# A change to a kernel

A Trainium2 kernel in Tile for eight cores. Each change is traced through the code before it is run; then its result is given, and at the end why.

## The inputs

From the reference program:

~~~python
kernel_name = 'mk_adaln_d2_jaxref_r8_ca90e5'
~~~

The reference program's inputs, by name, type and shape, before any split over the cores:

~~~text
L0_attn_hidden_states: bfloat16 [8, 256, 128]
L0_attn_Wq: bfloat16 [128, 128]
L0_attn_bq: bfloat16 [128]
L0_attn_Wv: bfloat16 [128, 128]
L0_attn_bv: bfloat16 [128]
L0_attn_anomaly_matrix: bfloat16 [128, 128]
L0_ffn_router_w: bfloat16 [128, 8]
L0_ffn_router_b: bfloat16 [8]
L0_ffn_sw1: bfloat16 [128, 256]
L0_ffn_sb1: bfloat16 [256]
L0_ffn_sw2: bfloat16 [256, 128]
L0_ffn_sb2: bfloat16 [128]
L0_ffn_rw1: bfloat16 [8, 128, 256]
L0_ffn_rb1: bfloat16 [8, 256]
L0_ffn_rw2: bfloat16 [8, 256, 128]
L0_ffn_rb2: bfloat16 [8, 128]
L0_c: bfloat16 [8, 128]
L0_wmod: bfloat16 [128, 768]
L1_attn_Wq: bfloat16 [128, 128]
L1_attn_bq: bfloat16 [128]
L1_attn_Wk: bfloat16 [128, 128]
L1_attn_bk: bfloat16 [128]
L1_attn_Wv: bfloat16 [128, 128]
L1_attn_bv: bfloat16 [128]
L1_attn_temperature: bfloat16 [16, 1, 1]
L1_ffn_gate_w: bfloat16 [8, 128]
L1_ffn_w_gate: bfloat16 [8, 128, 176]
L1_ffn_w_up: bfloat16 [8, 128, 176]
L1_ffn_w_down: bfloat16 [8, 176, 128]
L1_ffn_sw_gate: bfloat16 [128, 176]
L1_ffn_sw_up: bfloat16 [128, 176]
L1_ffn_sw_down: bfloat16 [176, 128]
L1_ffn_shared_gate_w: bfloat16 [1, 128]
L1_c: bfloat16 [8, 128]
L1_wmod: bfloat16 [128, 768]
~~~

## The kernel

This version passes the check below.

~~~python
import ml_dtypes
import numpy as np
import concourse.tile as tile
from concourse import mybir
F32 = mybir.dt.float32
F16 = mybir.dt.float16
BF16 = mybir.dt.bfloat16
AF = mybir.ActivationFunctionType
ALU = mybir.AluOpType
AX = mybir.AxisListType
CORES = ("core_a", "core_b", "hbm")
def input_shard_spec():
    return {
        "L0_attn_hidden_states": (CORES, None, None),
        "L0_c": (CORES, None),
        "L1_c": (CORES, None),
    }
def kernel(tc: tile.TileContext, ins: dict, outs: list) -> None:
    nc = tc.nc
    V, T, G, SP = nc.vector, nc.tensor, nc.gpsimd, nc.sync
    out = outs[0]
    cst = np.zeros((128, 132), np.float32)
    cst[:, :128] = np.eye(128)
    for j in range(4):
        cst[:, 128 + j] = ((np.arange(128) % 32) // 8 == j).astype(np.float32)
    cb = np.zeros((128, 256), np.float32)
    cb[:, :128] = np.eye(128)
    cb[:16, 128:256] = (np.arange(128)[None, :] // 8 == np.arange(16)[:, None]).astype(np.float32)
    cb_d = nc.inline_tensor(cb.astype(ml_dtypes.bfloat16), name="cb")
    s9 = np.repeat(np.eye(9), 128, axis=1)
    s9_d = nc.inline_tensor(s9.astype(ml_dtypes.bfloat16), name="s9")
    cst_d = nc.inline_tensor(cst, name="cst")
    with tc.sbuf_pool(name="sb", bufs=1) as sb, tc.sbuf_pool(name="wk", bufs=3) as wk, tc.psum_pool(
        name="ps", bufs=2
    ) as ps:
        def A(shape, dt=F32):
            return ps.tile(shape, dt, tag="a", name="a", bufs=4)
        def B(shape, dt=F32):
            return ps.tile(shape, dt, tag="b", name="b", bufs=3)
        class ActQueue:
            def __init__(self, eng):
                self.eng, self.cur, self.since = eng, None, []
            def table(self, name):
                ld = self.eng.preload_act_table_set(name)
                for p in self.since:
                    tc.add_manual_dep(
                        ld.ins,
                        p.name,
                        mybir.DependencyInfo(mybir.DependencyClass.NoSync, mybir.DependencyReason.DATA),
                        reason="table",
                    )
                self.cur, self.since = ld.ins, [ld.ins]
            def _do(self, f, *a, after=None, **k):
                with tc.issue_after(after.ins if after is not None else self.cur):
                    r = f(*a, **k)
                self.since.append(r.ins)
                return r
            def activation(self, *a, **k):
                return self._do(self.eng.activation, *a, **k)
            def copy(self, *a, **k):
                return self._do(self.eng.copy, *a, **k)
            def mul(self, *a, **k):
                return self._do(self.eng.mul, *a, **k)
        S = ActQueue(nc.scalar)
        S.table("natural_log_exp_and_others")
        def load(name, shape, src, eng=SP, dt=BF16):
            t = sb.tile(shape, dt, name=name)
            eng.dma_start(out=t[:], in_=src)
            return t
        def col(ap):
            return ap.rearrange("(p o) -> p o", o=1)
        def row(ap):
            return ap.rearrange("(o p) -> o p", o=1)
        x_sb = load("x_sb", [128, 2, 128], ins["L0_attn_hidden_states"][0].rearrange("(p j) d -> p j d", j=2))
        c0 = load("c0", [128, 1], ins["L0_c"][:, :].rearrange("o p -> p o"))
        wm0 = load("wm0", [128, 768], ins["L0_wmod"][:, :])
        cs = load("cs", [128, 132], cst_d[:, :], dt=F32)
        ident = cs[:, 0:128]
        am0 = load("am0", [128, 128], ins["L0_attn_anomaly_matrix"][:, :])
        wq0 = load("wq0", [128, 128], ins["L0_attn_Wq"][:, :])
        cbt = load("cbt", [128, 256], cb_d[:, :])
        identb = cbt[:, 0:128]
        c1 = load("c1", [128, 1], ins["L1_c"][:, :].rearrange("o p -> p o"))
        wv0 = load("wv0", [128, 128], ins["L0_attn_Wv"][:, :])
        w1 = sb.tile([128, 9, 256], BF16, name="w1")
        w2 = sb.tile([128, 9, 2, 128], BF16, name="w2")
        SP.dma_start(out=w1[:, 8, :], in_=ins["L0_ffn_sw1"][:, :])
        SP.dma_start(out=w1[:, 0:8, :], in_=ins["L0_ffn_rw1"][:, :, :].rearrange("e d h -> d e h"))
        SP.dma_start(out=w2[:, 8, :, :], in_=ins["L0_ffn_sw2"][:, :].rearrange("(p c) d -> p c d", c=2))
        SP.dma_start(out=w2[:, 0:8, :, :], in_=ins["L0_ffn_rw2"][:, :, :].rearrange("e (p c) d -> p e c d", c=2))
        wm1 = load("wm1", [128, 768], ins["L1_wmod"][:, :])
        wqkv = sb.tile([128, 384], BF16, name="wqkv")
        for i, n in enumerate(("k", "v", "q")):
            SP.dma_start(out=wqkv[:, i * 128 : (i + 1) * 128], in_=ins["L1_attn_W" + n][:, :])
        wg = sb.tile([128, 9, 176], BF16, name="wg")
        wu = sb.tile([128, 9, 176], BF16, name="wu")
        wd = sb.tile([88, 9, 2, 128], BF16, name="wd")
        SP.dma_start(out=wg[:, 0:8, :], in_=ins["L1_ffn_w_gate"][:, :, :].rearrange("e d h -> d e h"))
        SP.dma_start(out=wg[:, 8, :], in_=ins["L1_ffn_sw_gate"][:, :])
        SP.dma_start(out=wu[:, 0:8, :], in_=ins["L1_ffn_w_up"][:, :, :].rearrange("e d h -> d e h"))
        SP.dma_start(out=wu[:, 8, :], in_=ins["L1_ffn_sw_up"][:, :])
        SP.dma_start(out=wd[:, 0:8, :, :], in_=ins["L1_ffn_w_down"][:, :, :].rearrange("e (p c) d -> p e c d", c=2))
        SP.dma_start(out=wd[:, 8, :, :], in_=ins["L1_ffn_sw_down"][:, :].rearrange("(p c) d -> p c d", c=2))
        sel9 = load("sel9", [9, 9, 128], s9_d[:, :].rearrange("e (a b) -> e a b", a=9))
        bq0 = load("bq0", [128, 1], col(ins["L0_attn_bq"][:]), G)
        bv0 = load("bv0", [1, 128], row(ins["L0_attn_bv"][:]), G)
        rwr = load("rwr", [128, 8], ins["L0_ffn_router_w"][:, :], G)
        rbr = load("rbr", [1, 8], row(ins["L0_ffn_router_b"][:]), G)
        rows = sb.tile([9, 3, 128], BF16, name="rows")
        rb1 = rows[:, 0:2, :].rearrange("e a b -> e (a b)")
        G.dma_start(out=rb1[0:8, :], in_=ins["L0_ffn_rb1"][:, :])
        G.dma_start(out=rb1[8:9, :], in_=row(ins["L0_ffn_sb1"][:]))
        G.dma_start(out=rows[0:8, 2, :], in_=ins["L1_ffn_gate_w"][:, :])
        G.dma_start(out=rows[8:9, 2, :], in_=ins["L1_ffn_shared_gate_w"][:, :])
        b2 = sb.tile([9, 128], BF16, name="b2")
        G.dma_start(out=b2[0:8, :], in_=ins["L0_ffn_rb2"][:, :])
        G.dma_start(out=b2[8:9, :], in_=row(ins["L0_ffn_sb2"][:]))
        temp = load("temp", [16, 1], ins["L1_attn_temperature"][:, 0, :], G)
        brow = sb.tile([1, 384], BF16, name="brow")
        for i, n in enumerate(("k", "v", "q")):
            G.dma_start(out=brow[:, i * 128 : (i + 1) * 128], in_=row(ins["L1_attn_b" + n][:]))
        eps = sb.tile([128, 3], F32, name="eps")
        V.memset(eps[:, 2:3], 1e-9)
        V.memset(eps[:, 0:1], 1e-5)
        V.memset(eps[:, 1:2], 1e-18)
        onesb = sb.tile([128, 256], BF16, name="onesb")
        V.memset(onesb[:], 1.0)
        o01 = sb.tile([128, 2, 2], F32, name="o01")
        V.memset(o01[:, :, 0], 0.0)
        V.memset(o01[:, :, 1], 1.0)
        ones32 = sb.tile([128, 128], F32, name="ones32")
        V.memset(ones32[:], 1.0)
        wps = ps.tile([128, 256], F32, tag="w", name="w", bufs=1)
        def warm(n, after=None):
            def go():
                for _ in range(n):
                    T.matmul(wps[:], onesb[:, 0:128], onesb[:], start=True, stop=True)
            if after is None:
                go()
            else:
                with tc.issue_after(after.ins):
                    go()
        warm(15)
        def silu_col(c, nm, after=None):
            e = sb.tile([128, 1], F32, name="sl" + nm)
            S.activation(e[:], c[:], AF.Exp, scale=-1.0, after=after)
            V.tensor_scalar(e[:], e[:], 1.0, None, op0=ALU.add)
            V.reciprocal(e[:], e[:])
            V.tensor_tensor(e[:], e[:], c[:], op=ALU.mult)
            return e
        def hilo_col(e, nm):
            hc = sb.tile([128, 2], BF16, name="hc" + nm)
            V.tensor_copy(hc[:, 0:1], e[:])
            t = V.tensor_tensor(hc[:, 1:2], e[:], hc[:, 0:1], op=ALU.subtract)
            return hc, t
        def mod_cols(wm, hl, nm):
            mc = B([128, 2, 2])
            for i, k in enumerate((0, 1, 3, 4)):
                for t in range(2):
                    T.matmul(mc[:, i // 2, i % 2 : i % 2 + 1], wm[:, k * 128 : (k + 1) * 128], hl[:, t : t + 1], start=t == 0, stop=t == 1)
            m = sb.tile([128, 2, 2], F32, name="mc" + nm)
            V.tensor_tensor(m[:], mc[:], o01[:], op=ALU.add)
            return m
        def gate_rows(wm, hl):
            mb = B([128, 2, 128])
            for i, k in enumerate((2, 5)):
                for t in range(2):
                    T.matmul(mb[:, i, :], hl[:, t, :], wm[:, k * 128 : (k + 1) * 128], start=t == 0, stop=t == 1)
            return mb
        def ln_T(x, nm, table=None, split=True):
            st = wk.tile([128, 2, 6], F32, name="ln_st")
            mv = sb.tile([128, 2, 2], F32, name="mv" + nm)
            rs = sb.tile([128, 2], F32, name="rs" + nm)
            for j in range(2):
                V.bn_stats(st[:, j, :], x[:, j, :])
            for j in range(2):
                V.bn_aggr(mv[:, j, :], st[:, j, :])
            S.activation(rs[:], mv[:, :, 1], AF.Ln, bias=eps[:, 0:1])
            S.activation(rs[:], rs[:], AF.Exp, scale=-0.5)
            if table:
                S.table(table)
            xn = sb.tile([128, 2, 128], F32, name="xn" + nm)
            tp = [B([128, 128]) for _ in range(2)] if split else [B([128, 256])]
            for j in range(2):
                V.tensor_scalar(xn[:, j, :], x[:, j, :], mv[:, j, 0:1], rs[:, j : j + 1], op0=ALU.subtract, op1=ALU.mult)
                t = T.transpose(tp[j][:] if split else tp[0][:, j * 128 : (j + 1) * 128], xn[:, j, :], ident)
            warm(5, t)
            return tp if split else tp[0]
        isq = float(1.0 / np.sqrt(128.0))
        st0 = sb.tile([128, 2, 6], F32, name="st0")
        mv0 = sb.tile([128, 2, 2], F32, name="mva")
        rs0 = sb.tile([128, 2], F32, name="rsa")
        for j in range(2):
            V.bn_stats(st0[:, j, :], x_sb[:, j, :])
        sl0 = silu_col(c0, "0")
        for j in range(2):
            V.bn_aggr(mv0[:, j, :], st0[:, j, :])
        hc0, last_hc = hilo_col(sl0, "0")
        S.activation(rs0[:], mv0[:, :, 1], AF.Ln, bias=eps[:, 0:1])
        S.activation(rs0[:], rs0[:], AF.Exp, scale=-0.5)
        mc0 = mod_cols(wm0, hc0, "0")
        xn = sb.tile([128, 2, 128], F32, name="xna")
        tp = [B([128, 128]) for _ in range(2)]
        for j in range(2):
            with tc.issue_after(last_hc.ins):
                V.tensor_scalar(xn[:, j, :], x_sb[:, j, :], mv0[:, j, 0:1], rs0[:, j : j + 1], op0=ALU.subtract, op1=ALU.mult)
            T.transpose(tp[j][:], xn[:, j, :], ident)
        bps = A([128, 128])
        T.matmul(bps[:], am0[:], wq0[:], start=True, stop=True)
        hT = sb.tile([128, 256], F32, name="hT")
        sq = sb.tile([128, 256], F32, name="sq")
        for j in range(2):
            o, q = slice(j * 128, j * 128 + 128), slice(128 - j * 128, 256 - j * 128)
            last_h = V.tensor_scalar(hT[:, o], tp[j][:], mc0[:, 0, 1:2], mc0[:, 0, 0:1], op0=ALU.mult, op1=ALU.add)
            S.activation(sq[:, q], tp[1 - j][:], AF.Square, scale=mc0[:, 0, 1:2], bias=mc0[:, 0, 0:1])
        ssb = A([128, 256])
        for j in (1, 0):
            T.matmul(ssb[:, j * 128 : j * 128 + 128], ones32[:], sq[:, j * 128 : j * 128 + 128], start=True, stop=True)
        bhl = sb.tile([128, 2, 128], BF16, name="bhl")
        S.copy(bhl[:, 0, :], bps[:])
        last_b = V.tensor_tensor(bhl[:, 1, :], bps[:], bhl[:, 0, :], op=ALU.subtract)
        gps = A([128, 129])
        for t in range(2):
            T.matmul(gps[:, 0:128], wq0[:], bhl[:, t, :], start=t == 0, stop=t == 1)
        for t in range(2):
            tm = T.matmul(gps[:, 128:129], bhl[:, t, :], bq0[:], start=t == 0, stop=t == 1)
        warm(3, tm)
        nb = sb.tile([128, 256], F32, name="nb")
        S.activation(nb[:], ssb[:], AF.Ln, bias=eps[:, 1:2])
        S.activation(nb[:], nb[:], AF.Exp, scale=0.5)
        gsb = sb.tile([128, 129], F32, name="gsb")
        V.tensor_scalar(gsb[:], gps[:], isq, None, op0=ALU.mult)
        rb = sb.tile([128, 256], F32, name="rb")
        S.activation(rb[:], nb[:], AF.Ln, bias=eps[:, 2:3])
        last_rb = S.activation(rb[:], rb[:], AF.Exp, scale=-1.0)
        yps = A([128, 256])
        t = T.matmul(yps[:], gsb[:, 0:128], hT[:], start=True, stop=True)
        warm(12, t)
        hl0 = sb.tile([128, 2, 128], BF16, name="hl0")
        with tc.issue_after(last_b.ins):
            V.tensor_scalar(hl0[:, 0, :], ones32[:], sl0[:, 0:1], None, op0=ALU.mult)
            V.scalar_tensor_tensor(hl0[:, 1, :], ones32[:], sl0[:, 0:1], hl0[:, 0, :], op0=ALU.mult, op1=ALU.subtract)
        mb = gate_rows(wm0, hl0)
        ng = sb.tile([128, 256], F32, name="ng")
        V.tensor_scalar(ng[:], nb[:], 1e-9, gsb[:, 128:129], op0=ALU.add, op1=ALU.mult)
        yT = sb.tile([128, 256], F32, name="yT")
        V.tensor_tensor(yT[:], yps[:], ng[:], op=ALU.add)
        sT = sb.tile([128, 256], F32, name="sT")
        last_s = V.tensor_tensor(sT[:], hT[:], rb[:], op=ALU.mult)
        gt0 = sb.tile([128, 2, 128], F32, name="gt0")
        gg0 = sb.tile([128, 2, 128], F32, name="gg0")
        with tc.issue_after(last_s.ins):
            V.tensor_scalar(gt0[:], mb[:], 0.0, 0.5, op0=ALU.is_ge, op1=ALU.subtract)
        scp = [A([128, 256]) for _ in range(2)]
        for i in range(2):
            t = T.matmul(scp[i][:], yT[:, i * 128 : (i + 1) * 128], sT[:], start=True, stop=True)
        nrm = sb.tile([128, 2], F32, name="nrm")
        rbc = sb.tile([128, 2], F32, name="rbc")
        ssc = B([128, 2])
        for j in range(2):
            T.matmul(ssc[:, j : j + 1], sq[:, j * 128 : (j + 1) * 128], ones32[:, 0:1], start=True, stop=True)
        S.activation(nrm[:], ssc[:], AF.Ln, bias=eps[:, 1:2], after=last_rb)
        S.activation(nrm[:], nrm[:], AF.Exp, scale=0.5)
        S.activation(rbc[:], nrm[:], AF.Ln, bias=eps[:, 2:3])
        S.activation(rbc[:], rbc[:], AF.Exp, scale=-1.0)
        identh = sb.tile([128, 128], F16, name="identh")
        wvT = sb.tile([128, 128], F32, name="wvT")
        wvp = B([128, 128], BF16)
        T.transpose(wvp[:], wv0[:], identb)
        with tc.issue_after(last_b.ins):
            V.tensor_copy(identh[:], identb)
            V.tensor_copy(wvT[:], wvp[:])
        P0 = sb.tile([128, 2, 256], F16, name="P0")
        z0 = sb.tile([128, 2], F32, name="z0")
        m0 = sb.tile([128, 2], F32, name="m0")
        ptp = [A([128, 2, 128], F16) for _ in range(2)]
        PT = sb.tile([128, 2, 256], F16, name="PT")
        vps = B([128, 2, 128])
        v0 = sb.tile([128, 2, 128], F16, name="v0")
        for j in range(2):
            T.matmul(vps[:, j, :], sT[:, j * 128 : (j + 1) * 128], wvT[:], start=True, stop=False)
            t = T.matmul(vps[:, j, :], onesb[0:1, 0:128], bv0[:], start=False, stop=True)
        warm(1, t)
        last_m = last_s
        for i in range(2):
            with tc.issue_after(last_m.ins):
                V.tensor_reduce(out=m0[:, i : i + 1], in_=scp[i][:], op=ALU.max, axis=AX.X, negate=True)
            last_m = V.tensor_tensor(m0[:, i : i + 1], m0[:, i : i + 1], rbc[:, i : i + 1], op=ALU.mult)
            last_pc = S.activation(P0[:, i, :], scp[i][:], AF.Exp, bias=m0[:, i : i + 1], scale=rbc[:, i : i + 1], accum_out=z0[:, i : i + 1])
            for k in range(2):
                t = T.transpose(ptp[i][:, k, :], P0[:, i, k * 128 : (k + 1) * 128], identh[:])
        with tc.issue_after(last_m.ins):
            V.scalar_tensor_tensor(gg0[:], mb[:], 4.0, gt0[:], op0=ALU.mult, op1=ALU.mult)
            V.scalar_tensor_tensor(gg0[:], gg0[:], 0.5, gt0[:], op0=ALU.max, op1=ALU.mult)
            V.tensor_tensor(v0[:], vps[:], gg0[:, 0:1, :].to_broadcast([128, 2, 128]), op=ALU.mult)
        rz = sb.tile([128, 2], F32, name="rz")
        x1 = sb.tile([128, 2, 128], F32, name="x1")
        for i in range(2):
            V.reciprocal(rz[:, i : i + 1], z0[:, i : i + 1])
        for i in range(2):
            last_p = V.tensor_copy(PT[:, :, i * 128 : (i + 1) * 128], ptp[i][:])
            V.tensor_tensor(rz[:, i : i + 1], rz[:, i : i + 1], nrm[:, i : i + 1], op=ALU.mult)
            cps = B([128, 128])
            for k in range(2):
                last_ctx = t = T.matmul(cps[:], PT[:, k, i * 128 : (i + 1) * 128], v0[:, k, :], start=k == 0, stop=k == 1)
            last_x1 = V.scalar_tensor_tensor(x1[:, i, :], cps[:], rz[:, i : i + 1], x_sb[:, i, :], op0=ALU.mult, op1=ALU.add)
        warm(10, t)
        rtp = A([128, 3, 10], BF16)
        with tc.issue_after(last_ctx.ins):
            for c in range(2):
                T.transpose(rtp[:, c, 0:9], rb1[:, c::2], identb[0:9, 0:9])
            T.transpose(rtp[:, 2, 0:9], rows[:, 2, :], identb[0:9, 0:9])
        w2g = sb.tile([128, 18, 128], F16, name="w2g")
        b2g = sb.tile([9, 128], F32, name="b2g")
        for lo, hi in ((0, 4), (16, 18), (4, 10), (10, 16)):
            G.tensor_tensor(
                w2g[:, lo:hi, :],
                w2[:].rearrange("p e c d -> p (e c) d")[:, lo:hi, :],
                gg0[:, 1:2, :].to_broadcast([128, hi - lo, 128]),
                op=ALU.mult,
            )
            if lo == 16:
                G.tensor_tensor(b2g[:], b2[:], gg0[0:9, 1, :], op=ALU.mult)
        def route(l, nm, renorm):
            mx = sb.tile([128, 2, 8], F32, name="mx" + nm)
            for j in range(2):
                V.max(out=mx[:, j, :], in_=l[:, j, 0:8])
            l8 = l[:, :, 0:8]
            d = sb.tile([128, 2, 8], F32, name="d" + nm)
            V.tensor_tensor(d[:], l8, mx[:, :, 0:1].to_broadcast([128, 2, 8]), op=ALU.subtract)
            S.activation(d[:], d[:], AF.Tanh, scale=0.5)
            msk = sb.tile([128, 2, 8], F32, name="k" + nm)
            V.tensor_tensor(msk[:], l8, mx[:, :, 1:2].to_broadcast([128, 2, 8]), op=ALU.is_ge)
            den = sb.tile([128, 2, 8], F32, name="n" + nm)
            V.tensor_scalar(den[:], d[:], -1.0, 1.0, op0=ALU.mult, op1=ALU.add)
            V.reciprocal(den[:], den[:])
            e = sb.tile([128, 2, 8], F32, name="e" + nm)
            V.scalar_tensor_tensor(e[:], d[:], 1.0, den[:], op0=ALU.add, op1=ALU.mult)
            em = sb.tile([128, 2, 8], F32, name="em" + nm)
            V.tensor_tensor(em[:], e[:], msk[:], op=ALU.mult)
            z = sb.tile([128, 2, 1], F32, name="z" + nm)
            V.tensor_reduce(out=z[:, :, 0], in_=em[:] if renorm else e[:], op=ALU.add, axis=AX.X)
            V.reciprocal(z[:], z[:])
            w = sb.tile([128, 2, 9], F32, name="w" + nm)
            V.tensor_tensor(w[:, :, 0:8], em[:], z[:].to_broadcast([128, 2, 8]), op=ALU.mult)
            return w
        def mod_T(tp, m, nm):
            h16 = sb.tile([128, 256], F16, name="h16" + nm)
            for j in range(2):
                sl = slice(j * 128, (j + 1) * 128)
                if j == 0:
                    V.tensor_scalar(h16[:, sl], tp[j][:], m[:, 1:2], m[:, 0:1], op0=ALU.mult, op1=ALU.add)
                else:
                    S.activation(h16[:, sl], tp[j][:], AF.Identity, scale=m[:, 1:2], bias=m[:, 0:1])
            return h16
        def copy_T(tp, nm):
            x32 = sb.tile([128, 256], F32, name="x32" + nm)
            for j in range(2):
                t = V.tensor_copy(x32[:, j * 128 : (j + 1) * 128], tp[j][:])
            return x32, t
        def router_prep(m, rw, nm, after, brow_=None):
            k = rw.shape[-1]
            rm = sb.tile([128, k], F32, name="rm" + nm)
            rf = sb.tile([128, k], F32, name="rf" + nm)
            sbc = sb.tile([128, 128], F32, name="sbc" + nm)
            rb_ = sb.tile([128, 1, k], F32, name="rb" + nm)
            S.mul(sbc[:], ones32[:], m[:, 0:1], after=after)
            S.copy(rf[:], rw, after=after)
            S.mul(rm[:], rw, m[:, 1:2], after=after)
            bp = A([128, k])
            with tc.issue_after(last_ctx.ins):
                T.matmul(bp[:], sbc[:], rf[:], start=True, stop=brow_ is None)
                if brow_ is not None:
                    T.matmul(bp[:], onesb[0:1, 0:128], brow_, start=False, stop=True)
            return rm, rb_, bp
        rm0, rb0, bp0 = router_prep(mc0[:, 1, :], rwr[:], "0", last_pc, rbr[:])
        def router_logits(x32, rm, rb_, nm, nw):
            k = rm.shape[-1]
            lg = B([128, 2, k])
            for j in range(2):
                t = T.matmul(lg[:, j, :], x32[:, j * 128 : (j + 1) * 128], rm[:], start=True, stop=True)
            warm(nw, t)
            l = sb.tile([128, 2, k], F32, name="lr" + nm)
            V.tensor_tensor(l[:], lg[:], rb_[:].to_broadcast([128, 2, k]), op=ALU.add)
            return l
        def prep1(after):
            with tc.issue_after(after.ins):
                mc1 = mod_cols(wm1, hc1, "1")
            mb1 = gate_rows(wm1, hl1)
            tps = A([128, 1])
            bkp = A([128, 128])
            with tc.issue_after(last_ctx.ins):
                T.matmul(tps[:], cbt[0:16, 128:256], temp[:], start=True, stop=True)
                T.matmul(bkp[:], onesb[0:1, 0:128], brow[:, 0:128], start=True, stop=True)
            bkb = sb.tile([128, 128], F32, name="bkb")
            S.copy(bkb[:], bkp[:])
            tcol = sb.tile([128, 1], F32, name="tcol")
            S.copy(tcol[:], tps[:])
            tmk = sb.tile([128, 4], F32, name="tmk")
            with tc.issue_after(after.ins):
                V.tensor_tensor(tmk[:], cs[:, 128:132], tcol[:].to_broadcast([128, 4]), op=ALU.mult)
            return mc1, mb1, bkb, tmk
        tp = ln_T(x1, "b", "gelu_and_others")
        h16 = mod_T(tp, mc0[:, 1, :], "b")
        x32, last_c = copy_T(tp, "b")
        S.copy(rb0[:, 0, :], bp0[:])
        rcol = sb.tile([128, 2, 9], F32, name="rcol")
        S.copy(rcol[:], rtp[:, 0:2, 0:9])
        rcolb = sb.tile([128, 9], BF16, name="rcolb")
        S.copy(rcolb[:], rtp[:, 2, 0:9])
        with tc.issue_after(last_c.ins):
            sl1 = silu_col(c1, "1", last_rb)
            hc1, _ = hilo_col(sl1, "1")
        hf1 = sb.tile([128, 128], F32, name="hf1")
        hl1 = sb.tile([128, 2, 128], BF16, name="hl1")
        G.tensor_scalar(hf1[:], ones32[:], sl1[:, 0:1], None, op0=ALU.mult)
        G.tensor_copy(hl1[:, 0, :], hf1[:])
        G.tensor_tensor(hl1[:, 1, :], hf1[:], hl1[:, 0, :], op=ALU.subtract)
        mc1, mb1, bkb, tmk = prep1(last_c)
        x2 = sb.tile([128, 2, 128], F32, name="x2")
        wr0 = None
        for n, e in enumerate([0, 1, 2, 3, 8, 4, 5, 6, 7]):
            up = A([128, 2, 256])
            a1 = wk.tile([128, 2, 256], F16, name="a1", bufs=6)
            for c in range(2):
                T.matmul(up[:, c, :], w1[:, e, c::2], h16[:], start=True, stop=True)
            for c in range(2):
                last_g = S.activation(a1[:, c, :], up[:, c, :], AF.Gelu, bias=rcol[:, c, e : e + 1])
            if n == 0:
                r = sb.tile([128, 2, 128], F32, name="gr1")
                S.copy(r[:], mb1[:], after=last_g)
                t = sb.tile([128, 2, 128], F32, name="gt1")
                G.tensor_scalar(t[:], r[:], 0.0, 0.5, op0=ALU.is_ge, op1=ALU.subtract)
                b = sb.tile([128, 2, 128], F32, name="gb1")
                G.tensor_tensor(b[:], r[:], t[:], op=ALU.mult)
                G.tensor_scalar(b[:], b[:], 4.0, 0.5, op0=ALU.mult, op1=ALU.max)
                gg1 = sb.tile([128, 2, 128], F32, name="gg1")
                G.tensor_tensor(gg1[:], b[:], t[:], op=ALU.mult)
                dga = sb.tile([128, 128], F32, name="dga")
                G.tensor_tensor(dga[:], ident, gg1[:, 0, :], op=ALU.mult)
                wdg = sb.tile([88, 18, 128], F16, name="wdg")
                G.tensor_tensor(wdg[:], wd[:].rearrange("p e c d -> p (e c) d"), gg1[0:88, 1:2, :].to_broadcast([88, 18, 128]), op=ALU.mult)
                lr0 = router_logits(x32, rm0, rb0, "0", 0)
                wr0 = route(lr0, "r0", False)
                V.memset(wr0[:, :, 8], 1.0)
            if e == 8:
                wtp = B([9, 256])
                for j in range(2):
                    T.transpose(wtp[:, j * 128 : (j + 1) * 128], wr0[:, j, :], ident)
                wT = sb.tile([9, 256], F32, name="wT")
                V.tensor_copy(wT[:], wtp[:])
            dn = B([128, 2, 128])
            for j in range(2):
                for c in range(2):
                    t = T.matmul(dn[:, j, :], a1[:, c, j * 128 : (j + 1) * 128], w2g[:, 2 * e + c, :], start=c == 0, stop=c == 1 and e != 8)
                if e == 8:
                    T.matmul(dn[:, j, :], wT[:, j * 128 : (j + 1) * 128], b2g[:], start=False, stop=True)
            if e == 8:
                V.tensor_tensor(x2[:], dn[:], x2[:], op=ALU.add)
            else:
                xin = x1 if n == 0 else x2
                for j in range(2):
                    V.scalar_tensor_tensor(x2[:, j, :], dn[:, j, :], wr0[:, j, e : e + 1], xin[:, j, :], op0=ALU.mult, op1=ALU.add)
        rm1, rb1_, bp1 = router_prep(mc1[:, 1, :], rcolb[:], "1", last_g)
        S.copy(rb1_[:, 0, :], bp1[:])
        S.table("natural_log_exp_and_others")
        warm(10, t)
        tp = ln_T(x2, "c")
        h16 = mod_T(tp, mc1[:, 0, :], "c")
        v1 = sb.tile([128, 2, 128], F16, name="v1")
        k16 = sb.tile([128, 2, 128], F16, name="k16")
        km = sb.tile([128, 4, 2, 128], F16, name="km")
        for j in range(2):
            kp = B([128, 128])
            T.matmul(kp[:], h16[:, j * 128 : (j + 1) * 128], wqkv[:, 0:128], start=True, stop=True)
            V.tensor_tensor(k16[:, j, :], kp[:], bkb[:], op=ALU.add)
        for j in range(2):
            vp = B([128, 128])
            T.matmul(vp[:], h16[:, j * 128 : (j + 1) * 128], wqkv[:, 128:256], start=True, stop=False)
            T.matmul(vp[:], onesb[0:1, 0:128], brow[:, 128:256], start=False, stop=True)
            S.copy(v1[:, j, :], vp[:])
        qp = B([128, 256])
        T.matmul(qp[:], wqkv[:, 256:384], h16[:], start=True, stop=False)
        T.matmul(qp[:], brow[:, 256:384], onesb[0:1, :], start=False, stop=True)
        for m in range(4):
            V.tensor_scalar(km[:, m, :, :], k16[:], tmk[:, m : m + 1], None, op0=ALU.mult)
        qT = sb.tile([128, 2, 128], F32, name="qT")
        S.copy(qT[:].rearrange("p a b -> p (a b)"), qp[:])
        opsT = B([128, 2, 128])
        qs = sb.tile([128, 2, 128], BF16, name="qs")
        hs = [4 * g + m for m in range(4) for g in range(4)]
        WIDE = (1, 3, 5, 7, 9, 11, 13)
        st = {}
        def head_max(n):
            g, m = hs[n] // 4, hs[n] % 4
            r = slice(32 * g, 32 * g + 32)
            ap = A([128, 2, 256])
            for p1 in range(2):
                t = T.matmul(ap[:, p1, :], km[r, m, p1, :], v1[r, :, :].rearrange("p a b -> p (a b)"), start=True, stop=True)
            if n >= 10:
                warm(10 if n == 15 else 1, t)
            nm = wk.tile([128, 2], F32, name="nm", bufs=4)
            V.tensor_reduce(out=nm[:], in_=ap[:], op=ALU.max, axis=AX.X, negate=True)
            st[n] = (ap, nm)
        def head_exp(n):
            ap, nm = st[n]
            pe = wk.tile([128, 2, 256], BF16, name="pe", bufs=9)
            z = wk.tile([128, 2], F32, name="zz", bufs=9)
            zu = None
            if n in WIDE:
                for u in range(2):
                    S.activation(pe[:, u, :], ap[:, u, :], AF.Exp, bias=nm[:, u : u + 1])
                zt = wk.tile([128, 2, 128], BF16, name="zt")
                G.tensor_tensor(zt[:], pe[:, :, 0:128], pe[:, :, 128:256], op=ALU.add)
                zu = wk.tile([128, 2, 64], F32, name="zu", bufs=5)
                G.tensor_tensor(zu[:], zt[:, :, 0:64], zt[:, :, 64:128], op=ALU.add)
            else:
                for u in range(2):
                    S.activation(pe[:, u, :], ap[:, u, :], AF.Exp, bias=nm[:, u : u + 1], accum_out=z[:, u : u + 1])
            st[n] = (pe, z, zu)
        def head_norm(n):
            pe, z, zu = st[n]
            if n in WIDE:
                V.tensor_reduce(out=z[:], in_=zu[:], op=ALU.add, axis=AX.X)
            V.reciprocal(z[:], z[:])
            hc = slice(8 * hs[n], 8 * hs[n] + 8)
            (V if n >= 14 else G).tensor_tensor(qs[:, :, hc], qT[:, :, hc], z[:].unsqueeze(2).to_broadcast([128, 2, 8]), op=ALU.mult)
            st[n] = pe
        def head_out(n):
            pe = st.pop(n)
            hc = slice(8 * hs[n], 8 * hs[n] + 8)
            for j in range(2):
                for p1 in range(2):
                    t = T.matmul(opsT[:, j, hc], pe[:, p1, j * 128 : (j + 1) * 128], qs[:, p1, hc], start=p1 == 0, stop=p1 == 1)
            if 12 <= n < 15:
                warm(2, t)
        for n in range(16 + 7):
            for lag, f in ((0, head_max), (2, head_exp), (5, head_norm), (7, head_out)):
                if 0 <= n - lag < 16:
                    f(n - lag)
        oT = sb.tile([128, 2, 128], F32, name="oT")
        x3 = sb.tile([128, 2, 128], F32, name="x3")
        for j in range(2):
            S.copy(oT[:, j, :], opsT[:, j, :])
        for j in range(2):
            x3p = B([128, 128])
            t = T.matmul(x3p[:], oT[:, j, :], dga[:], start=True, stop=True)
            V.tensor_tensor(x3[:, j, :], x3p[:], x2[:, j, :], op=ALU.add)
        warm(10, t)
        tp = ln_T(x3, "d", "silu_and_others")
        h16 = mod_T(tp, mc1[:, 1, :], "d")
        x32, _ = copy_T(tp, "d")
        sl = sb.tile([88, 9, 2, 256], F16, name="sl")
        mls = sb.tile([88, 9, 2, 256], F16, name="mls")
        NU = 3
        def gate_proj(e):
            gp = A([128, 2, 256])
            for c in range(2):
                T.matmul(gp[0:88, c, :], wg[:, e, c::2], h16[:], start=True, stop=True)
            S.activation(sl[:, e, :, :], gp[0:88, :, :], AF.Silu)
        def up_proj(e, src):
            up = B([128, 2, 256])
            for c in range(2):
                T.matmul(up[0:88, c, :], wu[:, e, c::2], src, start=True, stop=True)
            return up
        def plain(e):
            up = up_proj(e, h16[:])
            with tc.issue_after(wlast.ins):
                V.tensor_tensor(mls[:, e, :, :], up[0:88], sl[:, e, :, :], op=ALU.mult)
        gate_proj(0)
        lr1 = router_logits(x32, rm1, rb1_, "1", 0)
        gate_proj(1)
        mx = sb.tile([128, 2, 8], F32, name="mx1")
        for j in range(2):
            V.max(out=mx[:, j, :], in_=lr1[:, j, 0:8])
        tw = sb.tile([128, 2, 2], F32, name="tw")
        V.tensor_tensor(tw[:, :, 0:1], mx[:, :, 0:1], mx[:, :, 1:2], op=ALU.subtract)
        V.tensor_copy(tw[:, :, 1:2], lr1[:, :, 8:9])
        S.activation(tw[:], tw[:], AF.Tanh, scale=0.5)
        m1 = sb.tile([128, 2, 8], F32, name="m1")
        m2 = sb.tile([128, 2, 8], F32, name="m2")
        V.tensor_tensor(m1[:], lr1[:, :, 0:8], mx[:, :, 0:1].to_broadcast([128, 2, 8]), op=ALU.is_ge)
        V.tensor_tensor(m2[:], lr1[:, :, 0:8], mx[:, :, 1:2].to_broadcast([128, 2, 8]), op=ALU.is_ge)
        V.scalar_tensor_tensor(m1[:], m2[:], -0.5, m1[:], op0=ALU.mult, op1=ALU.add)
        wr1 = sb.tile([128, 2, 9], F32, name="wr1")
        V.tensor_tensor(wr1[:, :, 0:8], m1[:], tw[:, :, 0:1].to_broadcast([128, 2, 8]), op=ALU.mult)
        V.tensor_scalar(wr1[:, :, 8:9], tw[:, :, 1:2], 0.5, 0.5, op0=ALU.mult, op1=ALU.add)
        wlast = V.scalar_tensor_tensor(wr1[:, :, 0:8], m2[:], 0.5, wr1[:, :, 0:8], op0=ALU.mult, op1=ALU.add)
        dn = ps.tile([128, 2, 128], F32, tag="w", name="w", bufs=1)
        hw = sb.tile([128, 9, 256], F16, name="hw")
        wbs = sb.tile([128, 9, 256], F16, name="wbs")
        def weights(e0, k):
            wb = A([128, 2, 256])
            for i in range(k):
                T.matmul(wb[:, i, :], sel9[:, e0 + i, :], wT1[:], start=True, stop=True)
            S.copy(wbs[:, e0 : e0 + k, :], wb[:, 0:k, :])
            for e in range(e0, e0 + k):
                if e >= NU:
                    G.tensor_tensor(hw[:, e, :], wbs[:, e, :], h16[:], op=ALU.mult)
        def weigh(e):
            V.tensor_tensor(mls[:, e, :, :], mls[:, e, :, :], wbs[0:88, e : e + 1, :].to_broadcast([88, 2, 256]), op=ALU.mult)
        def weighted(e):
            up = up_proj(e, hw[:, e, :])
            if e in (4, 6):
                us = wk.tile([88, 2, 256], F16, name="us")
                S.copy(us[:], up[0:88])
                V.tensor_tensor(mls[:, e, :, :], us[:], sl[:, e, :, :], op=ALU.mult)
            else:
                V.tensor_tensor(mls[:, e, :, :], up[0:88], sl[:, e, :, :], op=ALU.mult)
        def down(e):
            for j in range(2):
                for c in range(2):
                    T.matmul(
                        dn[:, j, :],
                        mls[:, e, c, j * 128 : (j + 1) * 128],
                        wdg[:, 2 * e + c, :],
                        start=e == 0 and c == 0 and j == 0,
                        stop=e == 8 and c == 1 and j == 1,
                    )
        gate_proj(2)
        plain(0)
        gate_proj(3)
        wtp = A([9, 256])
        for j in range(2):
            T.transpose(wtp[:, j * 128 : (j + 1) * 128], wr1[:, j, :], ident)
        wT1 = sb.tile([9, 256], F16, name="wT1")
        V.tensor_copy(wT1[:], wtp[:])
        plain(1)
        weights(3, 2)
        gate_proj(4)
        plain(2)
        weights(5, 2)
        weighted(3)
        gate_proj(5)
        weights(0, 2)
        weighted(4)
        weigh(0)
        down(0)
        gate_proj(6)
        weights(7, 2)
        weighted(5)
        weigh(1)
        down(1)
        down(3)
        weights(2, 1)
        gate_proj(7)
        weighted(6)
        down(4)
        gate_proj(8)
        weigh(2)
        down(2)
        weighted(7)
        down(5)
        weighted(8)
        down(6)
        down(7)
        down(8)
        mine = sb.tile([128, 256], BF16, name="mine")
        every = sb.tile([128, 8, 256], BF16, name="every")
        V.tensor_tensor(mine[:], dn[:].rearrange("p a b -> p (a b)"), x3[:].rearrange("p a b -> p (a b)"), op=ALU.add)
        halves = [slice(0, 64), slice(64, 128)]
        with tc.collective(replica_groups=[list(range(8))], shared_outs=[every[:]], sems=2) as cc:
            for i, h in enumerate(halves):
                cc.remote_dma_broadcast_einops(every[h], mine[h, :], remote_sem=cc.sems[i], repeat="R p f -> S p R f")
            for i, h in enumerate(halves):
                cc.wait_inc(cc.sems[i], 16, acquire=[every[h]])
                SP.dma_start(out=out.rearrange("r (p j) d -> p r (j d)", j=2)[h], in_=every[h])
~~~

## The check

Each version is built for the chip and then run in the instruction-level simulator with its race detector on. The run must end, and the outputs must be finite and agree with the reference within bounds. A version can fail by a data race, a semaphore race, a deadlock, NaN or inf, wrong values, a read of memory that it has not written, or a refusal by the build. The simulator fills memory that was never written with NaN and refuses most reads of bytes that still belong to an earlier tile. Tile gives a tile its slot at its first write; tiles of one tag take their slots in the order in which the code first writes them, while other ready work may be reordered; a deadlock over slots is found when the kernel is built.

## Change 1, to the kernel above

~~~diff
--- before.py
+++ after.py
@@ -27,7 +27,7 @@
     cb[:, :128] = np.eye(128)
     cb[:16, 128:256] = (np.arange(128)[None, :] // 8 == np.arange(16)[:, None]).astype(np.float32)
     cb_d = nc.inline_tensor(cb.astype(ml_dtypes.bfloat16), name="cb")
-    s9 = np.repeat(np.eye(9), 128, axis=1)
+    s9 = np.repeat(np.eye(128, 9), 128, axis=1)
     s9_d = nc.inline_tensor(s9.astype(ml_dtypes.bfloat16), name="s9")
     cst_d = nc.inline_tensor(cst, name="cst")
     with tc.sbuf_pool(name="sb", bufs=1) as sb, tc.sbuf_pool(name="wk", bufs=3) as wk, tc.psum_pool(
@@ -101,7 +101,7 @@
         SP.dma_start(out=wu[:, 8, :], in_=ins["L1_ffn_sw_up"][:, :])
         SP.dma_start(out=wd[:, 0:8, :, :], in_=ins["L1_ffn_w_down"][:, :, :].rearrange("e (p c) d -> p e c d", c=2))
         SP.dma_start(out=wd[:, 8, :, :], in_=ins["L1_ffn_sw_down"][:, :].rearrange("(p c) d -> p c d", c=2))
-        sel9 = load("sel9", [9, 9, 128], s9_d[:, :].rearrange("e (a b) -> e a b", a=9))
+        sel9 = load("sel9", [128, 9, 128], s9_d[:, :].rearrange("e (a b) -> e a b", a=9))
         bq0 = load("bq0", [128, 1], col(ins["L0_attn_bq"][:]), G)
         bv0 = load("bv0", [1, 128], row(ins["L0_attn_bv"][:]), G)
         rwr = load("rwr", [128, 8], ins["L0_ffn_router_w"][:, :], G)
@@ -130,6 +130,8 @@
         V.memset(o01[:, :, 1], 1.0)
         ones32 = sb.tile([128, 128], F32, name="ones32")
         V.memset(ones32[:], 1.0)
+        wT1 = sb.tile([128, 256], F16, name="wT1")
+        V.memset(wT1[:], 0.0)
         wps = ps.tile([128, 256], F32, tag="w", name="w", bufs=1)
         def warm(n, after=None):
             def go():
@@ -153,8 +155,8 @@
             V.tensor_copy(hc[:, 0:1], e[:])
             t = V.tensor_tensor(hc[:, 1:2], e[:], hc[:, 0:1], op=ALU.subtract)
             return hc, t
-        def mod_cols(wm, hl, nm):
-            mc = B([128, 2, 2])
+        def mod_cols(wm, hl, nm, tag=B):
+            mc = tag([128, 2, 2])
             for i, k in enumerate((0, 1, 3, 4)):
                 for t in range(2):
                     T.matmul(mc[:, i // 2, i % 2 : i % 2 + 1], wm[:, k * 128 : (k + 1) * 128], hl[:, t : t + 1], start=t == 0, stop=t == 1)
@@ -381,12 +383,11 @@
                 t = T.matmul(lg[:, j, :], x32[:, j * 128 : (j + 1) * 128], rm[:], start=True, stop=True)
             warm(nw, t)
             l = sb.tile([128, 2, k], F32, name="lr" + nm)
-            V.tensor_tensor(l[:], lg[:], rb_[:].to_broadcast([128, 2, k]), op=ALU.add)
-            return l
+            t = V.tensor_tensor(l[:], lg[:], rb_[:].to_broadcast([128, 2, k]), op=ALU.add)
+            return l, t
         def prep1(after):
             with tc.issue_after(after.ins):
-                mc1 = mod_cols(wm1, hc1, "1")
-            mb1 = gate_rows(wm1, hl1)
+                mc1 = mod_cols(wm1, hc1, "1", A)
             tps = A([128, 1])
             bkp = A([128, 128])
             with tc.issue_after(last_ctx.ins):
@@ -399,7 +400,7 @@
             tmk = sb.tile([128, 4], F32, name="tmk")
             with tc.issue_after(after.ins):
                 V.tensor_tensor(tmk[:], cs[:, 128:132], tcol[:].to_broadcast([128, 4]), op=ALU.mult)
-            return mc1, mb1, bkb, tmk
+            return mc1, bkb, tmk
         tp = ln_T(x1, "b", "gelu_and_others")
         h16 = mod_T(tp, mc0[:, 1, :], "b")
         x32, last_c = copy_T(tp, "b")
@@ -408,15 +409,6 @@
         S.copy(rcol[:], rtp[:, 0:2, 0:9])
         rcolb = sb.tile([128, 9], BF16, name="rcolb")
         S.copy(rcolb[:], rtp[:, 2, 0:9])
-        with tc.issue_after(last_c.ins):
-            sl1 = silu_col(c1, "1", last_rb)
-            hc1, _ = hilo_col(sl1, "1")
-        hf1 = sb.tile([128, 128], F32, name="hf1")
-        hl1 = sb.tile([128, 2, 128], BF16, name="hl1")
-        G.tensor_scalar(hf1[:], ones32[:], sl1[:, 0:1], None, op0=ALU.mult)
-        G.tensor_copy(hl1[:, 0, :], hf1[:])
-        G.tensor_tensor(hl1[:, 1, :], hf1[:], hl1[:, 0, :], op=ALU.subtract)
-        mc1, mb1, bkb, tmk = prep1(last_c)
         x2 = sb.tile([128, 2, 128], F32, name="x2")
         wr0 = None
         for n, e in enumerate([0, 1, 2, 3, 8, 4, 5, 6, 7]):
@@ -427,6 +419,38 @@
             for c in range(2):
                 last_g = S.activation(a1[:, c, :], up[:, c, :], AF.Gelu, bias=rcol[:, c, e : e + 1])
             if n == 0:
+                lr0, last_l = router_logits(x32, rm0, rb0, "0", 0)
+                wr0 = route(lr0, "r0", False)
+                with tc.issue_after(last_l.ins):
+                    sl1 = silu_col(c1, "1", last_rb)
+                    hc1, _ = hilo_col(sl1, "1")
+                hf1 = sb.tile([128, 128], F32, name="hf1")
+                hl1 = sb.tile([128, 2, 128], BF16, name="hl1")
+                G.tensor_scalar(hf1[:], ones32[:], sl1[:, 0:1], None, op0=ALU.mult)
+                G.tensor_copy(hl1[:, 0, :], hf1[:])
+                G.tensor_tensor(hl1[:, 1, :], hf1[:], hl1[:, 0, :], op=ALU.subtract)
+                V.memset(wr0[:, :, 8], 1.0)
+                mc1, bkb, tmk = prep1(last_l)
+            if n == 2:
+                wtp = B([9, 256])
+                for j in range(2):
+                    T.transpose(wtp[:, j * 128 : (j + 1) * 128], wr0[:, j, :], ident)
+                wT = sb.tile([9, 256], F32, name="wT")
+                V.tensor_copy(wT[:], wtp[:])
+            dn = B([128, 2, 128])
+            for j in range(2):
+                for c in range(2):
+                    t = T.matmul(dn[:, j, :], a1[:, c, j * 128 : (j + 1) * 128], w2g[:, 2 * e + c, :], start=c == 0, stop=c == 1 and e != 8)
+                if e == 8:
+                    T.matmul(dn[:, j, :], wT[:, j * 128 : (j + 1) * 128], b2g[:], start=False, stop=True)
+            if e == 8:
+                V.tensor_tensor(x2[:], dn[:], x2[:], op=ALU.add)
+            else:
+                xin = x1 if n == 0 else x2
+                for j in range(2):
+                    V.scalar_tensor_tensor(x2[:, j, :], dn[:, j, :], wr0[:, j, e : e + 1], xin[:, j, :], op0=ALU.mult, op1=ALU.add)
+            if n == 2:
+                mb1 = gate_rows(wm1, hl1)
                 r = sb.tile([128, 2, 128], F32, name="gr1")
                 S.copy(r[:], mb1[:], after=last_g)
                 t = sb.tile([128, 2, 128], F32, name="gt1")
@@ -440,27 +464,6 @@
                 G.tensor_tensor(dga[:], ident, gg1[:, 0, :], op=ALU.mult)
                 wdg = sb.tile([88, 18, 128], F16, name="wdg")
                 G.tensor_tensor(wdg[:], wd[:].rearrange("p e c d -> p (e c) d"), gg1[0:88, 1:2, :].to_broadcast([88, 18, 128]), op=ALU.mult)
-                lr0 = router_logits(x32, rm0, rb0, "0", 0)
-                wr0 = route(lr0, "r0", False)
-                V.memset(wr0[:, :, 8], 1.0)
-            if e == 8:
-                wtp = B([9, 256])
-                for j in range(2):
-                    T.transpose(wtp[:, j * 128 : (j + 1) * 128], wr0[:, j, :], ident)
-                wT = sb.tile([9, 256], F32, name="wT")
-                V.tensor_copy(wT[:], wtp[:])
-            dn = B([128, 2, 128])
-            for j in range(2):
-                for c in range(2):
-                    t = T.matmul(dn[:, j, :], a1[:, c, j * 128 : (j + 1) * 128], w2g[:, 2 * e + c, :], start=c == 0, stop=c == 1 and e != 8)
-                if e == 8:
-                    T.matmul(dn[:, j, :], wT[:, j * 128 : (j + 1) * 128], b2g[:], start=False, stop=True)
-            if e == 8:
-                V.tensor_tensor(x2[:], dn[:], x2[:], op=ALU.add)
-            else:
-                xin = x1 if n == 0 else x2
-                for j in range(2):
-                    V.scalar_tensor_tensor(x2[:, j, :], dn[:, j, :], wr0[:, j, e : e + 1], xin[:, j, :], op0=ALU.mult, op1=ALU.add)
         rm1, rb1_, bp1 = router_prep(mc1[:, 1, :], rcolb[:], "1", last_g)
         S.copy(rb1_[:, 0, :], bp1[:])
         S.table("natural_log_exp_and_others")
@@ -497,8 +500,8 @@
             ap = A([128, 2, 256])
             for p1 in range(2):
                 t = T.matmul(ap[:, p1, :], km[r, m, p1, :], v1[r, :, :].rearrange("p a b -> p (a b)"), start=True, stop=True)
-            if n >= 10:
-                warm(10 if n == 15 else 1, t)
+            if n == 15:
+                warm(14, t)
             nm = wk.tile([128, 2], F32, name="nm", bufs=4)
             V.tensor_reduce(out=nm[:], in_=ap[:], op=ALU.max, axis=AX.X, negate=True)
             st[n] = (ap, nm)
@@ -532,8 +535,6 @@
             for j in range(2):
                 for p1 in range(2):
                     t = T.matmul(opsT[:, j, hc], pe[:, p1, j * 128 : (j + 1) * 128], qs[:, p1, hc], start=p1 == 0, stop=p1 == 1)
-            if 12 <= n < 15:
-                warm(2, t)
         for n in range(16 + 7):
             for lag, f in ((0, head_max), (2, head_exp), (5, head_norm), (7, head_out)):
                 if 0 <= n - lag < 16:
@@ -568,7 +569,7 @@
             with tc.issue_after(wlast.ins):
                 V.tensor_tensor(mls[:, e, :, :], up[0:88], sl[:, e, :, :], op=ALU.mult)
         gate_proj(0)
-        lr1 = router_logits(x32, rm1, rb1_, "1", 0)
+        lr1, _ = router_logits(x32, rm1, rb1_, "1", 0)
         gate_proj(1)
         mx = sb.tile([128, 2, 8], F32, name="mx1")
         for j in range(2):
@@ -589,12 +590,13 @@
         dn = ps.tile([128, 2, 128], F32, tag="w", name="w", bufs=1)
         hw = sb.tile([128, 9, 256], F16, name="hw")
         wbs = sb.tile([128, 9, 256], F16, name="wbs")
-        def weights(e0, k):
+        def weights(*es):
             wb = A([128, 2, 256])
-            for i in range(k):
-                T.matmul(wb[:, i, :], sel9[:, e0 + i, :], wT1[:], start=True, stop=True)
-            S.copy(wbs[:, e0 : e0 + k, :], wb[:, 0:k, :])
-            for e in range(e0, e0 + k):
+            for i, e in enumerate(es):
+                T.matmul(wb[:, i, :], sel9[:, e, :], wT1[:], start=True, stop=True)
+            step = es[-1] - es[0] if len(es) == 2 else 1
+            S.copy(wbs[:, es[0] : es[-1] + 1 : step, :], wb[:, 0 : len(es), :])
+            for e in es:
                 if e >= NU:
                     G.tensor_tensor(hw[:, e, :], wbs[:, e, :], h16[:], op=ALU.mult)
         def weigh(e):
@@ -623,36 +625,35 @@
         wtp = A([9, 256])
         for j in range(2):
             T.transpose(wtp[:, j * 128 : (j + 1) * 128], wr1[:, j, :], ident)
-        wT1 = sb.tile([9, 256], F16, name="wT1")
-        V.tensor_copy(wT1[:], wtp[:])
+        V.tensor_copy(wT1[0:9, :], wtp[:])
+        gate_proj(4)
         plain(1)
-        weights(3, 2)
-        gate_proj(4)
         plain(2)
-        weights(5, 2)
+        weights(3, 4)
+        weights(0, 1)
+        gate_proj(5)
+        weights(2, 5)
+        weigh(0)
+        gate_proj(6)
         weighted(3)
-        gate_proj(5)
-        weights(0, 2)
+        weigh(1)
+        weights(6, 7)
+        down(0)
+        gate_proj(7)
         weighted(4)
-        weigh(0)
-        down(0)
-        gate_proj(6)
-        weights(7, 2)
+        weigh(2)
+        down(1)
+        weights(8)
         weighted(5)
-        weigh(1)
-        down(1)
+        gate_proj(8)
+        down(2)
         down(3)
-        weights(2, 1)
-        gate_proj(7)
         weighted(6)
         down(4)
-        gate_proj(8)
-        weigh(2)
-        down(2)
+        down(5)
         weighted(7)
-        down(5)
+        down(6)
         weighted(8)
-        down(6)
         down(7)
         down(8)
         mine = sb.tile([128, 256], BF16, name="mine")
~~~

### Trace

1. Hunks in order.
- `s9` becomes `np.repeat(np.eye(128, 9), 128, axis=1)`, shape (128, 1152); `sel9` grows from 9 to 128 partitions.
- `wT1` moves to the setup section as [128, 256] F16 with `V.memset(wT1[:], 0.0)`.
- `mod_cols` takes `tag=B`.
- `router_logits` returns `(l, t)`.
- `prep1` drops `gate_rows` and puts `mc1` under PSUM tag a.
- The block `sl1`/`hc1`/`hl1`/`prep1` moves into the expert loop at n == 0, after the router; `wT` moves from e == 8 to n == 2; `mb1`, `gg1`, `dga`, `wdg` move to the end of n == 2.
- Head section: `warm` calls are removed, and n == 15 gets 14.
- `weights(*es)` takes explicit experts with a strided output.
- `wT1[0:9, :]` is written in place, and the tail of gate/up/down calls is reordered.

2. The selector. `np.eye(128, 9)` has ones at (e, e) for e = 0..8 and zeros in rows 9..127. After the repeat, row e holds ones in columns 128e..128e+127. `rearrange("e (a b) -> e a b", a=9)` gives [128, 9, 128], the tile shape. For e = 5, `sel9[:, 5, :]` has a row of ones on partition 5 only, so the product is row 5 of `wT1` on all 128 outputs.
Do partitions 9..127 of `wT1` hold anything? The memset covers [128, 256], then `V.tensor_copy(wT1[0:9, :], wtp[:])` replaces rows 0..8. Both are tracked writes before the matmul, and zero times zero adds nothing. Bytes per partition are unchanged: 2304 for `sel9`, 512 for `wT1`. Start partitions are 0. Closed.

3. Names in the moved block. At n == 0 the order is `lr0, last_l = router_logits(...)`, `wr0 = route(...)`, `sl1`, `hc1`, `hf1`, `hl1`, the memset of `wr0[:, :, 8]`, then `mc1, bkb, tmk = prep1(last_l)`. `prep1` reads `hc1` from the enclosing function at call time, by which point it is bound; it no longer needs `hl1`. `mc1`, `bkb` and `tmk` are first used after the loop. `lr1, _ =` unpacks the second call. `last_l` is a vector instruction, so `issue_after` orders only vector instructions, each after something already traced. At n == 2, `gate_rows(wm1, hl1)` reads `hl1`, written at n == 0.
Does the reuse of `t` as an SBUF tile hurt `warm(10, t)` after the loop? Trips n = 3..8 reassign `t = T.matmul(dn...)`, so the final value is the last matmul of expert 7. Closed.

4. Loop by hand. n = 0, e = 0: `up`, two Gelu, router, `prep1`, then `dn`, and `x2` from `x1` with `wr0[:, j, 0]`. n = 1 is the plain path. n = 2, e = 2: `wtp` transposes the whole [128, 9] of `wr0`, column 8 included from the memset; `wT` is made; `dn`; `x2`; then `mb1` and its chain. n = 4, e = 8: `T.matmul(dn[:, j, :], wT[...], b2g[:], start=False, stop=True)` finds `wT` from n = 2. n = 8, e = 7 is plain. `dga` is next read at `x3p`, `wdg` at `down`, both long after. No read precedes its writer.

5. PSUM slots. Tags: a 4, b 3, w 1, eight banks, unchanged.
Tag a in code order: `rtp`, `bp0`, `up` (n = 0), `mc1`, `tps`, `bkp`, `up` (n = 1). Can a tile wait for a slot whose release is traced later? `rtp` has its last reads in the `rcol` and `rcolb` copies before the loop; `bp0` in the copy to `rb0`; `up` in its two Gelu; `mc1` in the `o01` add; `tps` and `bkp` in their scalar copies. At most two or three of these are open together against four slots.
Tag b: the two `tp` tiles are finished by `mod_T` and `copy_T`, then `lg`, `dn`, `dn`, `wtp`, `dn`, `mb1`; each is read out before the next is written. Every edge from `issue_after`, and from `table` to its list, points to an earlier instruction, so program order itself is feasible and slots within a tag go in that order. No cycle.

6. The scalar table. `silu_col(c1, "1", last_rb)` issues an Exp ordered only after `last_rb`, while the gelu table is current by trace order. The instruction still joins `since`, so the next `S.table` follows it. Could it run with a set that lacks Exp? The Trainium skill states that a missing function gives a smooth wrong result, and that a compiler pass normally puts a load before each activation that needs one. The Exp has the same `after` and the same trace-side table as in the earlier version; the move only delays its availability through later vector work, not through a new edge on the scalar engine. Its input `c1` is a plain DMA load. Not a new failure on the printed lines.

7. Accumulation in the shared bank of `mc1`. Four column groups each run start then stop. The Trainium skill warns that a start clears the written-bits of the whole bank and quadrants, so a second start between a group's two matmuls would destroy a partial sum. The traced order is t = 0, t = 1 per group, and two TensorE instructions on one bank keep queue order. The tag change alters the bank only. `gate_rows` likewise closes one group before the next. Closed.

8. `weights`. Calls: (3,4), (0,1), (2,5), (6,7), (8). For (2,5) the step is 3 and the slice `2:6:3` names 2 and 5, matching `wb[:, 0:2, :]`. For (3,4): `3:5:1`. For (8): `8:9:1` against `wb[:, 0:1, :]`. All nine experts appear once. The scalar engine reads PSUM and writes strided F16 SBUF, legal. `hw` is made for 3..8 as before.

9. Tail order, checking readers.
- `weigh(0)` follows weights(0,1) and plain(0); `weigh(1)` follows plain(1); `weigh(2)` follows weights(2,5) and plain(2).
- `weighted(3)` has hw 3 and gate 3; 4 has gate 4; 5 has weights(2,5) and gate 5; 6 has weights(6,7) and gate 6; 7 has gate 7; 8 has weights(8) and gate 8, all traced earlier.
- `down` runs 0, 1, ..., 8; each follows its `weigh` or `weighted`.

The start flag sits only on the first matmul of down(0); the columns of j = 1 then find clear bits and overwrite, and later downs add. The stop flag is on the last of down(8).
Tag w: the last `warm` with work precedes `dn`, since `router_logits` passes 0. The removed head `warm` calls have no reader of `wps`, so no wait is lost.

10. Weighing. No fault was found on any schedule. The riskiest new access is the full-height read `wT1[:]` with K = 128, closed by `V.memset(wT1[:], 0.0)`; next is the reordered tag-a sequence around `mc1`, closed because each tile's last reader is traced before its slot is needed. The forecast is that the version passes.

Verdict before the run: it passes the check (chance of passing: 90 in 100).

### Result

The version passed the check.

## Why change 1 passed

A near version produced NaN or inf:

~~~text
concourse.bass_interp.WorkerFailure: Worker process crashed during simulation: 1 (exit code 1), 2 (exit code 1), 3 (exit code 1), 4 (exit code 1), 5 (exit code 1), 6 (exit code 1), 7 (exit code 1), 8 (exit code 1)
Worker 1 raised bass_rust.NonfiniteError: b_509 has 256 nan elements, 11.11111111111111%
(The other workers' errors are in this exception's `raised`, and on stderr.)
~~~

From that version to this one:

~~~diff
--- before.py
+++ after.py
@@ -430,4 +430,5 @@
                 G.tensor_copy(hl1[:, 0, :], hf1[:])
                 G.tensor_tensor(hl1[:, 1, :], hf1[:], hl1[:, 0, :], op=ALU.subtract)
+                V.memset(wr0[:, :, 8], 1.0)
                 mc1, bkb, tmk = prep1(last_l)
             if n == 2:
~~~

The change moves the layer-1 preparation behind the router and moves the transposes of `wr0` from expert 8's trip to n == 2. The easiest place to break is column 8 of `wr0`. `route` allocates `w` as [128, 2, 9] but writes only `w[:, :, 0:8]`; the ninth column is written by `V.memset(wr0[:, :, 8], 1.0)` alone. The transposes at n == 2 read `wr0[:, j, :]`, all nine columns, and the row made from column 8 goes through `wT` into the matmul with `b2g`, as the weight of the shared expert's bias. In this version the memset stands at n == 0, ahead of those reads.

The near version differs from this one by that line only. Without it the column keeps the simulator's NaN fill. The message reports 256 NaN elements, 11.11111111111111%, so 2304 elements in all: 2304 is 128 × 2 × 9 and 256 is 128 × 2, one column of nine in both token halves. It also fits a [9, 256] tile with one bad row. The helper `B` names its tiles `b`, so `b_509` is likely `wtp = B([9, 256])`, whose row 8 is the transpose of column 8 of `wr0`.

The rule comes from the code and the check: every byte whose value goes on to be used must have been written, and the simulator fills unwritten memory with NaN.

The trace in hindsight. The forecast was right. Step 4 decided it: "column 8 included from the memset" is the fact that the near version's message confirms, and step 3 had listed the memset among the n == 0 lines. Step 10 named the K = 128 read of `wT1` and the tag-a sequence as the riskiest places and left column 8 out of its ranking, though step 4 had closed it.

No step that the verdict rests on is false. One clause of step 6 is loose: the edge to `last_l` holds the vector instructions that read the Exp's result, while the Exp itself still waits only for `last_rb` and its input, so the vector work does not delay it. Step 6 also rests partly on what a compiler pass does about table loads, which is not printed; the pass shows values within bounds in the simulator and settles nothing about a chip. The pass also settles the slot order of step 5 and the selector of step 2 as far as the check reaches.

To carry over. When a block that fills a tile in pieces is moved, list each column's writer and confirm that the small ones, such as a memset of the last column, still come before the first read of the whole tile.
